# Cross-attention, top-two expert layer, linear attention and quantised gated feed-forward

A Trainium2 kernel in raw Bass, and a series of changes to it. Each change is traced through the code, then its result is given.

The kernel pushes 1024 tokens, in two halves of 512, through a cross-attention step, eight routed experts, a linear-attention step and a quantised gated feed-forward step. Each engine runs its own program, and semaphores alone order one engine against another. The expert stage is 32 units of (expert, half, column block): the tensor engine fills `bank[4 + p % NB]`, the scalar engine applies Gelu, and from unit 8 on the Vector engine multiplies by the gate and the tensor engine accumulates the result into `bank[2 + h]`. Units of experts outside `NATIVE` are also split into a high part by the scalar engine and a low part by the Vector engine. Pool computes reciprocal deviations, low weight parts and the masked `kv` product, while small weight transposes share `bank[0]` and `bank[1]` inside the unit loops.

## The inputs

The reference program's inputs, by name, type and shape:

~~~text
x: float32 [4, 256, 128]
ctx_1024: float32 [4, 64, 128]
g_xattn: float32 [2]
g_ffn: float32 [2]
L0_xattn_Wq: float32 [128, 128]
L0_xattn_bq: float32 [128]
L0_xattn_Wk: float32 [128, 128]
L0_xattn_bk: float32 [128]
L0_xattn_Wv: float32 [128, 128]
L0_xattn_bv: float32 [128]
L0_ffn_router_w: float32 [8, 128]
L0_ffn_w1: float32 [8, 256, 128]
L0_ffn_w2: float32 [8, 128, 256]
L1_xattn_Wq: float32 [128, 128]
L1_xattn_bq: float32 [128]
L1_xattn_Wk: float32 [128, 128]
L1_xattn_bk: float32 [128]
L1_xattn_Wv: float32 [128, 128]
L1_xattn_bv: float32 [128]
L1_xattn_Wp: float32 [128, 128]
L1_xattn_bp: float32 [128]
L1_ffn_w_gate: float32 [384, 128]
L1_ffn_w_up: float32 [384, 128]
L1_ffn_w_down: float32 [128, 384]
~~~

## The kernel

This version passes the check below. Parts that the changes do not touch are left out, as marked.

~~~python
import numpy as np
D = 128
BATCH, SEQ, CTX = 4, 256, 64
TOKENS = BATCH * SEQ
HALVES = 2
HT = TOKENS // HALVES
TILES = HT // D
BPH = BATCH // HALVES
TPB = SEQ // D
EXPERTS = 8
FC = 2
HEADS, HD = 16, 8
INTER = 384
IC = INTER // D
QBLOCK = 32
NBLK = D // QBLOCK
LN_EPS = 1e-5
QMAX = 32767.0
WQMAX = 7.0
QMIN_SCALE = 1e-12
SIG_STEPS = 65536.0
ROUND = 1.5 * 2.0 ** 23
MAGIC = float(0x5F3759DF)
RS = 0.375 ** 0.5
PA = {"wq": 0, "wkT": 128, "wvT": 256, "ctxT": 384, "rwT": 640, "bq": 648, "bk": 649}
PA_COLS = 650
PB = {"wqT": 0, "wkT": 128, "wvT": 256, "wpT": 384}
PB_COLS = 512
ROW = {"bv0": 0, "bq1": 128, "bk1": 256, "bv1": 384, "bp1": 512, "g": 640}
ROW_COLS = 644
G_XATTN0, G_XATTN1, G_FFN0, G_FFN1 = 0, 1, 2, 3
def build(nc, x, packa, packb, rows, experts, lpbq, gates, out):
# ... lines 33 to 37 left out
    ACT = mybir.ActivationFunctionType
    ALU = mybir.AluOpType
    X = mybir.AxisListType.X
    ctx = ExitStack()
    with ctx:
        def sb(name, shape, dt=f32):
            return ctx.enter_context(nc.sbuf_tensor(name, shape, dt))
        def sem(name):
            return ctx.enter_context(nc.semaphore(name))
        bank = [ctx.enter_context(nc.psum_tensor(f"bank{i}", [128, 512], f32)) for i in range(8)]
# ... lines 48 to 57 left out
        def A(name, n):
            return pa[:, PA[name]:PA[name] + n]
        def B(name):
            return pb[:, PB[name]:PB[name] + D]
        def R(name, n=D):
            return row[0:1, ROW[name]:ROW[name] + n]
# ... lines 64 to 84 left out
        NUM, DEN = D, 2 * HEADS
# ... lines 86 to 104 left out
        NT = HALVES * TILES
# ... lines 106 to 116 left out
        NB = 4
# ... lines 118 to 122 left out
        def buffers(t, start, n):
            return [t[:, k * 512:(k + 1) * 512] for k in range(start, start + n)]
        h_hi, h_lo = buffers(high_parts, 0, NB), buffers(low_parts, 0, NB)
        w_hi, w_lo = buffers(we_hi, 0, EXPERTS), buffers(we_lo, 0, EXPERTS)
        def raw(e):
            return wexp[:, e * 512:(e + 1) * 512]
# ... lines 129 to 156 left out
        def third(t, dt=None):
            t = t if dt is None else t.bitcast(dt)
            return t.rearrange("p (c n) -> p c n", c=IC)
# ... lines 160 to 170 left out
        STG = ("x", "g", "u", "p", "o")
# ... lines 172 to 197 left out
        wqk_mm, wqk_ready, kv1_mm, k1_ready, k1_soft = map(
            sem, ("wqk_mm", "wqk_ready", "kv1_mm", "k1_ready", "k1_soft"))
        kv_mm, kv_raw_ready, kv_ready = map(sem, ("kv_mm", "kv_raw_ready", "kv_ready"))
        var_ready, rstd_ready, xn_ready, xT_mm, xT_ready = map(
            sem, ("var_ready", "rstd_ready", "xn_ready", "xT_mm", "xT_ready"))
        s_mm, s_sub, shift_ready, xn_act, pr_ready, prT_mm, prT_ready, pv_mm = map(
            sem, ("s_mm", "s_sub", "shift_ready", "xn_act", "pr_ready", "prT_mm", "prT_ready", "pv_mm"))
# ... lines 205 to 209 left out
        late_in = [sem(f"late_in{e}") for e in range(2)]
        pv_read, y0_ready, late_gated = map(sem, ("pv_read", "y0_ready", "late_gated"))
        rows_in = [sem(f"rows_in{k}") for k in range(4)]
        we_high, we_split, z_ready = map(sem, ("we_high", "we_split", "z_ready"))
        gelu_done, gated, hi_done, lo_done, y_done = map(
            sem, ("gelu_done", "gated", "hi_done", "lo_done", "y_done"))
        yT_ready, yN_mm, x3_ready = map(sem, ("yT_ready", "yN_mm", "x3_ready"))
        q_mm, q_sub, qe_ready, qeT_mm, qeT_ready, inv_ready, qn_ready = map(
            sem, ("q_mm", "q_sub", "qe_ready", "qeT_mm", "qeT_ready", "inv_ready", "qn_ready"))
        nd_mm, ao_ready, aoT_mm, aoT_ready, proj_mm, x4_ready = map(
            sem, ("nd_mm", "ao_ready", "aoT_mm", "aoT_ready", "proj_mm", "x4_ready"))
        x4T_mm, x4T_ready, wb_scale, wb_ready, wT_mm, wT_ready, wT_split = map(
            sem, ("x4T_mm", "x4T_ready", "wb_scale", "wb_ready", "wT_mm", "wT_ready", "wT_split"))
        amax_ready = {k: sem(f"amax_ready_{k}") for k in STG}
        gmax_ready = {k: sem(f"gmax_ready_{k}") for k in STG}
        mul_ready = {k: sem(f"mul_ready_{k}") for k in STG}
        xmax_mm, xmax_ready = map(sem, ("xmax_mm", "xmax_ready"))
        nx_ready, xq_ready, gu_mm, gu_ready, n3_ready = map(
            sem, ("nx_ready", "xq_ready", "gu_mm", "gu_ready", "n3_ready"))
        ng_ready, sg_ready, sq_ready, nu_ready, n4_ready, ohi_ready, olo_ready = map(
            sem, ("ng_ready", "sg_ready", "sq_ready", "nu_ready", "n4_ready", "ohi_ready", "olo_ready"))
        centre_ready, wqc_mm, wqc_ready, q_read = map(sem, ("centre_ready", "wqc_mm", "wqc_ready", "q_read"))
        bias_in = sem("bias_in")
        dn_mm, res_ready, nx_high, ohi_dve, scale_ready = map(
            sem, ("dn_mm", "res_ready", "nx_high", "ohi_dve", "scale_ready"))
        UNITS = EXPERTS * HALVES * FC
        FIRST = HALVES * FC
        LATE = 2
        GATED = LATE * FIRST
        NATIVE = (0, 1, 2, EXPERTS - 1)
        ORDER = [0, 1, 4, 5, 2, 3] + list(range(6, UNITS))
        UNIT = [(u // FIRST, (u // FC) % HALVES, u % FC) for u in ORDER]
        RING = 4
        def split(e):
            return e not in NATIVE
        def split_count(p):
            return sum(split(UNIT[k][0]) for k in range(p + 1))
        def slot_user(p):
            return max((k for k in range(p % NB, p, NB) if split(UNIT[k][0])), default=None)
        def pair_of(p):
            return (p - GATED) // FC
        PAIRS = [UNIT[p][:2] for p in range(GATED, UNITS, FC)]
        def rows_at(k):
            return half(gate_rows[k % RING // HALVES], k % HALVES)
        DVE_TILES = {1: 2, 2: 4, 3: 2, 4: 2, 7: 2, 8: 2}
        def by_act(n):
            return sum(DVE_TILES[k] < TILES for k in DVE_TILES if k <= n)
        def norms_to(n):
            return sum(k <= n for k in DVE_TILES)
        def nd_bank(h, k):
            return bank[6 + h] if k == 0 else bank[h]
        def half(t, h):
            return t[:, h * HT:(h + 1) * HT]
        def tiles(t, h):
            return t[:, h * TILES:(h + 1) * TILES, :]
        def by_head(t):
            return t[:, :].rearrange("p (a c) -> p a c", c=HD)
        block = ctx.enter_context(nc.Block())
        @block.sync
        def _(sp):
# ... lines 270 to 274 left out
            for k in range(2):
                part = slice(k * EXPERTS * 256, (k + 1) * EXPERTS * 256)
                sp.dma_start(wexp[:, part], experts[:, part]).then_inc(exp_in[k], 16)
            sp.dma_start(wq4[:, :, :], lpbq).then_inc(lpbq_in, 16)
# ... lines 279 to 286 left out
            for k in range(HALVES, len(PAIRS)):
                e, h = PAIRS[k]
                if k >= RING:
                    sp.wait_ge(gated, (k - RING + 1) * FC)
                sp.dma_start(rows_at(k), half(gates, h)[e:e + 1, :].broadcast_to([128, HT]))\
                    .then_inc(rows_in[k % RING], 16)
# ... lines 293 to 301 left out
        def _(pool):
            steps = [0]
            def step(ins):
                steps[0] += 1
                ins.then_inc(pool_step, 1)
                return steps[0]
            def link(ins):
                pool.wait_ge(pool_step, step(ins))
            def rstd_of(n):
                pool.wait_ge(var_ready, n)
                h = (n - 1) % HALVES
                pool.tensor_tensor(rstd[:, h, :], var[:, h, :], neg_half[:, :], ALU.pow).then_inc(rstd_ready, 1)
            pool.memset(ones[:, :], 1.0).then_inc(const_ready, 1)
            link(pool.memset(neg_half[:, :], -0.5))
            pool.memset(v1[:, :, D:D + 1], 1.0)
            pool.memset(par_load[:, :], 1.0)
            pool.iota(number[:, :], pattern=[[1, EXPERTS]], base=0, channel_multiplier=0,
                      allow_small_or_imprecise_dtypes=True).then_inc(number_ready, 1)
            pool.wait_ge(const_ready, 1)
            def low_weights(e):
                cols = slice(0, 512 if split(e) else 256)
                pool.wait_ge(we_high, e + 1)
                pool.tensor_tensor(w_lo[e][:, cols], raw(e)[:, cols], w_hi[e][:, cols].bitcast(f32), ALU.subtract)\
                    .then_inc(we_split, 1)
# ... lines 326 to 333 left out
            low_weights(1)
            rstd_of(3)
            rstd_of(4)
            pool.wait_ge(gate_ready, 1)
            low_weights(2)
            low_weights(3)
            pool.wait_ge(gate_ready, 2)
            for e in range(4, EXPERTS):
                low_weights(e)
            for b in range(BATCH):
                pool.tensor_tensor(kv[:, b, D + HEADS:], head_mask[:, :, 0], head_mask[:, :, 0], ALU.mult)
            pool.wait_ge(row_in, 16)
            pool.tensor_tensor(ones_r[:, :], ones[0:1, 0:128], ones[0:1, 0:128], ALU.mult)
            for k, name in ((1, "bp1"),):
                link(pool.tensor_tensor(row_hi[:, k, :], R(name), ones[0:1, 0:128], ALU.mult))
                pool.tensor_tensor(row_lo[:, k, :], R(name), row_hi[:, k, :].bitcast(f32), ALU.subtract)
            pool.drain().then_inc(const_late, 1)
            def low_columns(c):
                pool.wait_ge(wT_ready, c + 1)
                k = slice(IC * c, IC * c + IC)
                pool.tensor_tensor(wT_lo[:, k, :], wT[:, k, :], wT_hi[:, k, :].bitcast(f32), ALU.subtract)\
                    .then_inc(wT_split, 1)
            for c in range(IC):
                low_columns(c)
            mask = head_mask[:, :, 0]
            for k in range(BPH):
                pool.wait_ge(kv_raw_ready, k + 1)
                for h in range(HALVES):
                    b = h * BPH + k
                    pool.tensor_tensor(kv[:, b, 0:D], kv_raw[:, k, h, 0:D],
                                       head_mask[:, :, :].rearrange("p a b -> p (a b)"), ALU.mult)
                    pool.tensor_tensor(kv[:, b, D:D + HEADS], kv_raw[:, k, h, D:D + 1].broadcast_to([128, HEADS]), mask,
                                       ALU.mult)
                rstd_of(5 + k)
            pool.drain().then_inc(kv_ready, 1)
            for h in range(HALVES):
                r = inv[h][:, :, 1, :]
                for t in range(TILES):
                    pool.wait_ge(inv_ready, h * BPH + t // TPB + 1)
                    last = pool.tensor_tensor(by_head(qn[h])[:, t * HEADS:(t + 1) * HEADS, :],
                                              by_head(qe[h])[:, t * HEADS:(t + 1) * HEADS, :],
                                              r[:, t, :].unsqueeze(2).broadcast_to([128, HEADS, HD]), ALU.mult)
                last.then_inc(qn_ready, 1)
            rstd_of(7)
            rstd_of(8)
            pool.partition_all_reduce(par_load[:, 1:2], par_load[:, 0:1], 128, bass.bass_isa.ReduceOp.absmax)
            for k in STG[1:]:
                pool.wait_ge(amax_ready[k], 1)
                pool.partition_all_reduce(gmax[k][:, :], amax1[k][:, :], 128, bass.bass_isa.ReduceOp.absmax)\
                    .then_inc(gmax_ready[k], 1)
        @block.scalar
        def _(act):
            def evac(dst, src, ready, n, done):
                act.wait_ge(ready, n)
                act.activation(dst, src, ACT.Copy).then_inc(done, 1)
            def normalise(src, n):
                h = (n - 1) % HALVES
                if n > 2:
                    act.wait_ge(xT_mm, n - 2)
                act.wait_ge(shift_ready, norms_to(n))
                for t in range(DVE_TILES[n], TILES):
# ... lines 395 to 397 left out
            def high_weights(e):
                cols = slice(0, 512 if split(e) else 256)
                act.wait_ge(exp_in[2 * e // EXPERTS], 16)
                act.activation(w_hi[e][:, cols], raw(e)[:, cols], ACT.Copy).then_inc(we_high, 1)
# ... lines 402 to 406 left out
            act.activation(wqk[:, :], bank[5][:, 0:256], ACT.Copy).then_inc(wqk_ready, 1)
            evac(half(xT, 0), bank[6][:, :], xT_mm, 1, xT_ready)
            act.wait_ge(g_mm, 1)
            act.activation(tg[:, :], bank[2][:, 0:4], ACT.Tanh).then_inc(tg_ready, 1)
            evac(v0[:, :, :].rearrange("p b d -> p (b d)"), bank[3][:, 0:256], v0_mm, 1, v0_ready)
            def exp_scores(h):
                act.wait_ge(s_sub, h + 1)
                act.activation(sc[:, h, :, :], sc[:, h, :, :], ACT.Exp).then_inc(pr_ready, 1)
            def prob_columns(h):
                evac(prT[:, h, :, :].rearrange("p t d -> p (t d)"), bank[3][:, (1 - h) * 256:(2 - h) * 256],
                     prT_mm, h + 1, prT_ready)
# ... lines 418 to 428 left out
            act.wait_ge(k1_soft, 1)
            act.activation(k1e[:, :, :], k1[:, :, :], ACT.Exp).then_inc(k1_soft, 1)
            evac(half(xhi, 0), bank[0][:, :], xT_mm, 3, xhi_ready)
            act.activation(table_load[:, 0:1], row[0:1, 0:1], ACT.Gelu)
            def gelu(p):
                act.wait_ge(z_ready, p + 1)
                if NB <= p < GATED + NB:
                    act.wait_ge(y_done, p - NB + 1)
                elif p >= GATED + NB:
                    act.wait_ge(gated, p - NB - GATED + 1)
                act.activation(ge[p % NB][:, :], bank[4 + p % NB][:, :], ACT.Gelu).then_inc(gelu_done, 1)
            def high(p):
                act.wait_ge(gated, p - GATED + 1)
                if slot_user(p) is not None:
                    act.wait_ge(y_done, slot_user(p) + 1)
                act.activation(h_hi[p % NB][:, :], hm[p % NB][:, :], ACT.Copy).then_inc(hi_done, 1)
            def gate_tanh(h):
                act.wait_ge(dm_ready, h + 1)
                act.activation(ex_[:, h, :], g2_[:, h, :], ACT.Tanh, scale=0.5).then_inc(ex_ready, 1)
            def gate_columns(h):
                act.wait_ge(gateT_mm, h + 1)
                act.activation(half(gateT, h), bank[2 + h][0:EXPERTS, :], ACT.Copy).then_inc(gateT_ready[h], 1)
            def first_expert(h):
                evac(half(y0, h), bank[h][:, :], y_done, ORDER.index(FC * h + FC - 1) + 1, y0_ready)
            def weight_columns(c):
                act.wait_ge(wT_mm, c + 1)
                src = bank[c % 2][:, 0:IC * D].rearrange("p (c d) -> p c d", d=D)
                k = slice(IC * c, IC * c + IC)
                act.activation(wT_hi[:, k, :], src, ACT.Copy)
                act.activation(wT[:, k, :], src, ACT.Copy).then_inc(wT_ready, 1)
# ... lines 459 to 464 left out
            first_expert(0)
            evac(half(xhi, 1), bank[1][:, :], xT_mm, 4, xhi_ready)
            high_weights(3)
            gelu(4)
            gelu(5)
            gate_columns(0)
            high_weights(4)
            gate_tanh(1)
            gelu(6)
            gelu(7)
            first_expert(1)
            gate_columns(1)
            gelu(8)
            gelu(9)
            high_weights(5)
            gelu(10)
            gelu(11)
            high_weights(6)
            high_weights(7)
            for p in range(GATED, UNITS):
                if split(UNIT[p][0]):
                    high(p)
                if GATED + NB <= p + 2 < UNITS:
                    gelu(p + 2)
                if p in (20, 22, 24):
                    weight_columns((p - 20) // 2)
                if p == 19:
                    evac(wqc[:, :], bank[1][:, 0:D], wqc_mm, 1, wqc_ready)
            act.activation(table_load[:, 1:2], row[0:1, 0:1], ACT.Exp)
            for k in range(BPH):
                evac(kv_raw[:, k, :, :].rearrange("p h d -> p (h d)"), bank[2 + k][:, 0:HALVES * (D + 1)],
                     kv_mm, k + 1, kv_raw_ready)
                evac(half(xT, k), bank[6 + k][:, :], xT_mm, 5 + k, xT_ready)
            for h in range(HALVES):
                act.wait_ge(q_sub, h + 1)
                act.activation(qe[h][:, :], qe[h][:, :], ACT.Exp).then_inc(qe_ready, 1)
                evac(qeT[h], bank[4 + h][:, :], qeT_mm, h + 1, qeT_ready)
            for h in range(HALVES):
                evac(aoT[h], bank[4 + h][:, :], aoT_mm, h + 1, aoT_ready)
            act.activation(table_load[:, 0:1], row[0:1, 0:1], ACT.Sigmoid)
            for h in range(HALVES):
                normalise(x4, 7 + h)
            for h in range(HALVES):
                evac(half(x4T, h), bank[4 + h][:, :], x4T_mm, h + 1, x4T_ready)
            act.wait_ge(mul_ready["x"], 1)
            for h in range(HALVES):
                act.wait_ge(xT_mm, 7 + h)
                act.activation(half(nx, h), bank[6 + h][:, :], ACT.Copy, scale=mul["x"][:, :]).then_inc(xq_ready, 1)
            for n in range(IC * HALVES):
                act.wait_ge(gu_mm, n + 1)
                act.activation(half(gq[:, n // HALVES, :], n % HALVES), bank[n][:, :], ACT.Copy)\
# ... lines 516 to 542 left out
        def _(dve):
            steps = [0]
            def step(ins):
                steps[0] += 1
                ins.then_inc(dve_step, 1)
                return steps[0]
            def link(ins):
                dve.wait_ge(dve_step, step(ins))
# ... lines 551 to 558 left out
            dve.wait_ge(ident_ready, 4)
            dve.tensor_scalar(centre[:, :], ident[:, :], -1.0 / D, None, ALU.add).then_inc(centre_ready, 1)
            def statistics(src, h):
                for t in range(TILES):
                    m = step(dve.bn_stats(stats[:, h, t, :], src[:, h * TILES + t, :]))
                dve.wait_ge(dve_step, m)
                for t in range(TILES):
                    m = step(dve.bn_aggr(mv[:, h, t, :], stats[:, h, t, :]))
                dve.wait_ge(dve_step, m)
                dve.tensor_scalar(var[:, h, :], mv[:, h, :, 1], LN_EPS, None, ALU.add).then_inc(var_ready, 1)
            def rstd_of(n):
                h = (n - 1) % HALVES
                v = var[:, h, :]
                dve.wait_ge(var_ready, n)
                link(dve.tensor_scalar(rs_y[0][:, :].bitcast(i32), v.bitcast(i32), -0.5, MAGIC, ALU.mult, ALU.add))
                y0_, y1_ = rs_y[0][:, :], rs_y[1][:, :]
                link(dve.scalar_tensor_tensor(out=rs_v[:, :], in0=y0_, scalar=-0.5, in1=y0_,
                                              op0=ALU.mult, op1=ALU.mult))
                link(dve.tensor_tensor(rs_t[:, :], rs_v[:, :], v, ALU.mult))
                link(dve.scalar_tensor_tensor(out=y1_, in0=rs_t[:, :], scalar=1.5, in1=y0_,
                                              op0=ALU.add, op1=ALU.mult))
                link(dve.tensor_tensor(rs_v[:, :], y1_, y1_, ALU.mult))
                link(dve.scalar_tensor_tensor(out=rs_t[:, :], in0=rs_v[:, :], scalar=RS, in1=v,
                                              op0=ALU.mult, op1=ALU.mult))
                link(dve.scalar_tensor_tensor(out=rs_q[:, :], in0=rs_t[:, :], scalar=-10.0 * RS / 3.0,
                                              in1=rs_t[:, :], op0=ALU.add, op1=ALU.mult))
                dve.scalar_tensor_tensor(out=rstd[:, h, :], in0=rs_q[:, :], scalar=5.0 * RS * RS, in1=y1_,
                                         op0=ALU.add, op1=ALU.mult).then_inc(rstd_ready, 1)
            def normalise(src, n):
                h = (n - 1) % HALVES
# ... lines 589 to 591 left out
                if n > 2:
                    dve.wait_ge(xT_mm, n - 2)
                for t in range(DVE_TILES[n]):
                    last = dve.tensor_scalar(xn[:, h * TILES + t, :], src[:, h * TILES + t, :],
                                             mv[:, h, t, 0:1], rstd[:, h, t:t + 1], ALU.subtract, ALU.mult)
                last.then_inc(xn_ready, 1)
            def blocks(t):
                return t[:, :, :].rearrange("p c (b k) -> p (c b) k", k=QBLOCK)
            def over_block(t):
                return t[:, :].unsqueeze(2).broadcast_to([128, 3 * IC * NBLK, QBLOCK])
# ... lines 602 to 607 left out
            def weight_rounds():
                dve.wait_ge(dve_step, steps[0])
                dve.tensor_tensor(wb_n[:, :, :], blocks(wq4), over_block(wb_r), ALU.mult).then_inc(wb_scale, 1)
            def weight_values():
                dve.wait_ge(wb_scale, 1)
                dve.tensor_tensor(blocks(wb_i), wb_n[:, :, :], over_block(wb_s), ALU.mult).then_inc(wb_ready, 1)
# ... lines 614 to 619 left out
            def probability_sums(h):
                dve.wait_ge(pr_ready, h + 1)
                link(dve.tensor_reduce(ssum[:, h, :], sc[:, h, :, :], X, ALU.add))
                link(dve.reciprocal(smax[:, h, :], ssum[:, h, :]))
                link(dve.tensor_scalar(ssum[:, h, :], smax[:, h, :], tg[:, G_XATTN0:G_XATTN0 + 1], None, ALU.mult))
# ... lines 625 to 635 left out
            def low_tokens(h):
                dve.wait_ge(xhi_ready, h + 1)
                dve.tensor_tensor(half(xlo, h), bank[h][:, :], half(xhi, h).bitcast(f32), ALU.subtract)\
                    .then_inc(xlo_ready, 1)
            def router_tiles(h):
                return (tiles(t, h) for t in (lg_, best_, place_, top1_, top2_, gate_))
            wide_gates = [128, TILES, EXPERTS]
            def over(t):
                return t.broadcast_to(wide_gates)
# ... lines 645 to 663 left out
            def gates_of(h, n):
# ... lines 665 to 673 left out
                link(dve.tensor_tensor(top2, top2, over(g2.unsqueeze(2)), ALU.mult))
                dve.tensor_tensor(gate, top1, top2, ALU.add).then_inc(gate_ready, 1)
            def keys_by_head(t):
                return t[:, :, :].rearrange("p b (a c) -> p (b a) c", c=HD)
            kwide = [128, HALVES * HEADS, HD]
            def keys_less_max():
                dve.wait_ge(k1_ready, 1)
                link(dve.tensor_reduce(k1max[:, :], keys_by_head(k1), X, ALU.max))
                dve.tensor_tensor(keys_by_head(k1), keys_by_head(k1),
                                  k1max[:, :].unsqueeze(2).broadcast_to(kwide), ALU.subtract).then_inc(k1_soft, 1)
            def keys_sum():
                dve.wait_ge(k1_soft, 2)
                step(dve.tensor_reduce(k1sum[:, :], keys_by_head(k1e), X, ALU.add))
# ... lines 687 to 713 left out
            add_attention(1)
            statistics(x2, 1)
            top_values(0)
            normalise(x2, 4)
# ... lines 718 to 725 left out
            def gate_unit(p):
                k = pair_of(p)
                dve.wait_ge(gelu_done, p + 1)
                if UNIT[p][2] == 0:
                    dve.wait_ge(rows_in[k % RING], 16 * (k // RING + 1))
                if p >= GATED + NB:
                    if split(UNIT[p - NB][0]):
                        dve.wait_ge(hi_done, split_count(p - NB))
                    else:
                        dve.wait_ge(y_done, p - NB + 1)
                dve.tensor_tensor(hm[p % NB][:, :], ge[p % NB][:, :], rows_at(k), ALU.mult).then_inc(gated, 1)
            def low(p):
                dve.wait_ge(hi_done, split_count(p))
                if slot_user(p) is not None:
                    dve.wait_ge(y_done, slot_user(p) + 1)
                dve.tensor_tensor(h_lo[p % NB][:, :], hm[p % NB][:, :], h_hi[p % NB][:, :].bitcast(f32),
                                  ALU.subtract).then_inc(lo_done, 1)
            def late_gate(k, h):
                dve.wait_ge(late_in[k], 16)
                if k == 0:
                    dve.wait_ge(y0_ready, h + 1)
                    dve.tensor_tensor(half(y0, h), half(y0, h), half(late_rows[0], h), ALU.mult).then_inc(late_gated, 1)
                else:
                    dve.wait_ge(y_done, GATED)
                    dve.tensor_tensor(half(y1, h), bank[h][:, :], half(late_rows[1], h), ALU.mult)\
                        .then_inc(late_gated, 1)
            def late_sum(h):
                dve.wait_ge(late_gated, LATE * HALVES)
                dve.tensor_tensor(half(y0, h), half(y0, h), half(y1, h), ALU.add).then_inc(late_gated, 1)
            gate_unit(GATED)
            for p in range(GATED, UNITS):
                if p + 1 < UNITS:
                    gate_unit(p + 1)
                if split(UNIT[p][0]):
                    low(p)
                if p == 11:
                    weight_values()
                elif p in (13, 14):
                    late_gate(1, p - 13)
                elif p in (16, 17):
                    late_gate(0, p - 16)
                elif p in (19, 20):
                    late_sum(p - 19)
            def experts_sum(h):
                dve.wait_ge(y_done, UNITS - 2 * (HALVES - 1 - h))
                dve.wait_ge(late_gated, LATE * HALVES + h + 1)
                dve.tensor_tensor(half(yT, h), bank[2 + h][:, :], half(y0, h), ALU.add).then_inc(yT_ready, 1)
            experts_sum(0)
            def add_experts(h):
                dve.wait_ge(yN_mm, h + 1)
                dve.scalar_tensor_tensor(out=tiles(x3, h).rearrange("p t d -> p (t d)"), in0=bank[4 + h][:, :],
                                         scalar=tg[:, G_FFN0:G_FFN0 + 1],
                                         in1=tiles(x2, h).rearrange("p t d -> p (t d)"),
                                         op0=ALU.mult, op1=ALU.add).then_inc(x3_ready, 1)
                dve.wait_ge(x3_ready, h + 1)
            wide = [128, TILES * HEADS, HD]
            def q_values(h):
                dve.wait_ge(bias_in, 16)
                dve.wait_ge(rstd_ready, 5 + h)
                dve.wait_ge(q_mm, h + 1)
                for t in range(TILES):
                    k = slice(t * D, (t + 1) * D)
                    n = dve.scalar_tensor_tensor(out=qe[h][:, k], in0=bank[h][:, k], scalar=rstd[:, h, t:t + 1],
                                                 in1=bq_rows[:, :], op0=ALU.mult, op1=ALU.add)
                n.then_inc(q_read, 1)
            def q_less_max(h):
# ... lines 792 to 795 left out
            def nd(h, k):
                return nd_bank(h, k)[:, 0:TPB * (NUM + DEN)].rearrange("p (t c) -> p t c", c=NUM + DEN)
            def sums_inverted(h):
                for k in range(BPH):
                    dve.wait_ge(nd_mm, h * BPH + k + 1)
                    dve.reciprocal(inv[h][:, k * TPB:(k + 1) * TPB, :, :].rearrange("p t k a -> p t (k a)"),
                                   nd(h, k)[:, :, NUM:]).then_inc(inv_ready, 1)
            def attention(h):
                for t in range(TILES):
                    k = t // TPB
                    dve.wait_ge(inv_ready, h * BPH + k + 1)
                    n = step(dve.tensor_tensor(by_head(ao[h])[:, t * HEADS:(t + 1) * HEADS, :],
                                               nd(h, k)[:, t % TPB, 0:NUM].rearrange("p (a c) -> p a c", c=HD),
                                               inv[h][:, t, 0, :].unsqueeze(2).broadcast_to([128, HEADS, HD]),
                                               ALU.mult))
                return n
            def add_q(h, n):
                dve.wait_ge(dve_step, n)
                dve.wait_ge(qn_ready, h + 1)
                dve.tensor_tensor(ao[h], ao[h], qn[h][:, :], ALU.add).then_inc(ao_ready, 1)
            def add_linear_attention(h):
                dve.wait_ge(proj_mm, h + 1)
                dve.scalar_tensor_tensor(out=tiles(x4, h).rearrange("p t d -> p (t d)"), in0=bank[2 + h][:, :],
                                         scalar=tg[:, G_XATTN1:G_XATTN1 + 1],
                                         in1=tiles(x3, h).rearrange("p t d -> p (t d)"),
                                         op0=ALU.mult, op1=ALU.add).then_inc(x4_ready, 1)
                dve.wait_ge(x4_ready, h + 1)
            add_experts(0)
            experts_sum(1)
            statistics(x3, 0)
            add_experts(1)
            statistics(x3, 1)
            for h in range(HALVES):
                q_values(h)
                q_less_max(h)
            sums_inverted(0)
            add_q(0, attention(0))
            sums_inverted(1)
            add_q(1, attention(1))
            add_linear_attention(0)
            statistics(x4, 0)
            add_linear_attention(1)
            normalise(x4, 7)
            def tokens_max(column, t):
                step(dve.tensor_reduce(amax["x"][:, column:column + 1], t.rearrange("p t d -> p (t d)"),
                                       X, ALU.max, apply_absolute_value=True))
            statistics(x4, 1)
            dve.wait_ge(xn_ready, norms_to(7))
            dve.wait_ge(xn_act, by_act(7))
# ... lines 845 to 850 left out
            def max_over(k, n):
                dve.wait_ge(dve_step, steps[0])
                dve.tensor_reduce(amax1[k][:, :], amax[k][:, 0:n], X, ALU.max).then_inc(amax_ready[k], 1)
# ... lines 854 to 858 left out
            def product_of(out, a, b, n, c=None):
                dve.wait_ge(dve_step, n)
                return step(dve.tensor_scalar(out[:, :], a[:, :], b[:, :], c, ALU.mult,
                                              *(() if c is None else (ALU.mult,))))
            def scaled(out, a, b, n):
                dve.wait_ge(dve_step, n)
                return step(dve.tensor_scalar(out[:, :], a[:, :], b, None, ALU.mult))
# ... lines 866 to 873 left out
            def chunk_max(k, t, c, n):
                dve.wait_ge(dve_step, n)
                step(dve.tensor_reduce(amax[k][:, c:c + 1], t[:, c, :], X, ALU.max, apply_absolute_value=True))
# ... lines 877 to 895 left out
            def sigmoid_steps(c):
                dve.wait_ge(sg_ready, c + 1)
                return step(dve.tensor_scalar(sq[:, c, :], sg[:, c, :], SIG_STEPS, None, ALU.mult))
            def gate_product(c, n):
                if n:
                    dve.wait_ge(dve_step, n)
                return step(dve.tensor_tensor(pg[:, c, :], ng[:, c, :], sq[:, c, :], ALU.mult))
# ... lines 903 to 936 left out
            def gated_up(c):
                return step(dve.tensor_tensor(og[:, c, :], n3[:, c, :], nu[:, c, :], ALU.mult))
# ... lines 939 to 969 left out
            for h in range(HALVES):
                dve.wait_ge(dn_mm, h + 1)
                dve.scalar_tensor_tensor(out=half(res, h), in0=bank[6 + h][:, :], scalar=tscale[:, :],
                                         in1=half(x4T, h), op0=ALU.mult, op1=ALU.add).then_inc(res_ready, 1)
        @block.tensor
        def _(pe):
            mm = pe.matmul
            def keep_warm(b, n):
                for _ in range(n):
                    mm(bank[b][:, 0:256], zero16[:, 0:128], zero16[:, 0:256], start=True, stop=True)
            WARM_XN = {7: (1, 4), 8: (1, 20)}
            def transposes(dst, src, h, which=range(TILES)):
                for t in which:
                    last = pe.transpose(dst[:, t * 128:(t + 1) * 128], src[:, h * TILES + t, :], ident[:, :])
                return last
            def normalised(dst, n):
# ... lines 986 to 990 left out
                if DVE_TILES[n] < TILES:
                    pe.wait_ge(xn_act, by_act(n))
                    last = transposes(dst, xn, h, range(DVE_TILES[n], TILES))
                last.then_inc(xT_mm, 1)
            def three(dst, whi, wlo, xh, xl, start, stop, low_ready=None):
                mm(dst, whi, xh, start=start, stop=False)
# ... lines 997 to 1000 left out
            def bias_rows(dst, k):
                for part in (row_hi, row_lo):
                    mm(dst[:, :], ones_r[:, :], part[:, k, :].unsqueeze(1).broadcast_to([1, TILES, D]),
                       start=(part is row_hi), stop=False)
# ... lines 1005 to 1010 left out
            def score_bias(h):
                b = slice(h * BPH * CTX, (h + 1) * BPH * CTX)
                mm(bank[h][:, 0:TILES * CTX], A("bq", 1).broadcast_to([128, 128]),
                   kT[:, b].unsqueeze(1).broadcast_to([128, TPB, BPH * CTX]), start=True, stop=False)
            def score_products(h):
                s = bank[h][:, 0:TILES * CTX]
                pe.wait_ge(xT_ready, h + 1)
                for t in range(TILES):
                    b = h * BPH + t // TPB
# ... lines 1020 to 1041 left out
            pe.wait_ge(pa_in, 16)
            mm(bank[0][:, 0:256], A("wkT", D), A("ctxT", 256), start=True, stop=True).then_inc(kT_mm, 1)
            keep_warm(7, 5)
            pe.wait_ge(kT_ready, 1)
            mm(bank[5][:, 0:256], A("wq", D), kT[:, :], start=True, stop=True).then_inc(wqk_mm, 1)
            keep_warm(7, 6)
            pe.wait_ge(ident_ready, 4)
            normalised(bank[6], 1)
            pe.wait_ge(const_ready, 1)
            pe.wait_ge(row_in, 16)
            mm(bank[2][:, 0:4], ones[0:1, 0:128], R("g", 4), start=True, stop=True).then_inc(g_mm, 1)
            score_bias(0)
            keep_warm(7, 2)
# ... lines 1055 to 1073 left out
            def z_passes(p, which):
# ... lines 1075 to 1077 left out
                for n in which:
# ... lines 1079 to 1086 left out
                    else:
                        pe.wait_ge(xlo_ready, h + 1)
                        mm(out_, w_hi[e][:, k], half(xlo, h), start=False, stop=True).then_inc(z_ready, 1)
            def z_unit(p):
                z_passes(p, (0, 1, 2))
# ... lines 1092 to 1107 left out
            def y_first(p):
# ... lines 1109 to 1111 left out
                if e > 0 and c == 0:
                    pe.wait_ge(y0_ready, h + 1)
                mm(bank[h][:, :], raw(e)[:, k], ge[p % NB][:, :], start=c == 0, stop=c == FC - 1).then_inc(y_done, 1)
            def y_unit(p):
                e, h, c = UNIT[p]
                k = slice(256 + c * D, 256 + (c + 1) * D)
                start, stop = e == LATE and c == 0, e == EXPERTS - 1 and c == FC - 1
                if start:
                    pe.wait_ge(gateT_ready[h], 1)
                if split(e):
                    pe.wait_ge(hi_done, split_count(p))
                    last = three(bank[2 + h][:, :], w_hi[e][:, k], w_lo[e][:, k], h_hi[p % NB][:, :],
                                 h_lo[p % NB][:, :], start, stop, (lo_done, split_count(p)))
                else:
                    pe.wait_ge(gated, p - GATED + 1)
                    last = mm(bank[2 + h][:, :], raw(e)[:, k], hm[p % NB][:, :], start=start, stop=stop)
                last.then_inc(y_done, 1)
            def weight_columns(c):
                pe.wait_ge(wb_ready, 1)
                pe.wait_ge(late_gated, HALVES)
                if c >= 2:
                    pe.wait_ge(wT_ready, c - 1)
                if c == 1:
                    pe.wait_ge(wqc_ready, 1)
                for k in range(IC):
                    last = pe.transpose(bank[c % 2][:, k * D:(k + 1) * D], wb_i[:, IC * c + k, :], ident[:, :])
                last.then_inc(wT_mm, 1)
            def experts_to_tokens(h):
                pe.wait_ge(yT_ready, h + 1)
                for t in range(TILES):
                    last = pe.transpose(bank[4 + h][:, t * D:(t + 1) * D], half(yT, h)[:, t * D:(t + 1) * D],
                                        ident[:, :])
                last.then_inc(yN_mm, 1)
# ... lines 1145 to 1157 left out
            y_first(0)
            y_first(1)
            normalised(bank[1], 4)
            y_first(2)
            y_first(3)
            gate_columns(0)
            first_pair(4)
            logits(1, (6, 7))
            y_first(4)
            y_first(5)
            z_unit(8)
            gate_columns(1)
            z_unit(9)
            y_first(6)
            y_first(7)
            z_unit(10)
            z_unit(11)
            for p in range(GATED, UNITS):
                if p == UNITS - 1:
                    experts_to_tokens(0)
                y_unit(p)
                if p + NB < UNITS:
                    z_unit(p + NB)
                if p == 16:
                    pe.wait_ge(centre_ready, 1)
                    pe.wait_ge(late_gated, HALVES)
                    mm(bank[1][:, 0:D], centre[:, :], B("wqT"), start=True, stop=True).then_inc(wqc_mm, 1)
                if p in (17, 19, 21):
                    weight_columns((p - 17) // 2)
            def key_products(k):
                pe.wait_ge(k1_soft, 3)
                pe.wait_ge(yT_ready, k + 1)
                rows_ = slice(k * CTX, (k + 1) * CTX)
                for h in range(HALVES):
                    last = mm(bank[2 + k][:, h * (D + 1):(h + 1) * (D + 1)], k1[rows_, h, :], v1[rows_, h, :],
                              start=True, stop=True)
                last.then_inc(kv_mm, 1)
            pe.wait_ge(const_late, 1)
            pe.wait_ge(wT_ready, IC)
            key_products(0)
            pe.wait_ge(x3_ready, 1)
            transposes(bank[6], x3, 0).then_inc(xT_mm, 1)
            experts_to_tokens(1)
            key_products(1)
            pe.wait_ge(x3_ready, HALVES)
            transposes(bank[7], x3, 1).then_inc(xT_mm, 1)
            for h in range(HALVES):
                pe.wait_ge(xT_ready, 3 + h)
                for t in range(TILES):
                    last = mm(bank[h][:, t * D:(t + 1) * D], half(xT, h)[:, t * D:(t + 1) * D], wqc[:, :],
                              start=True, stop=True)
                last.then_inc(q_mm, 1)
            pe.wait_ge(kv_raw_ready, BPH)
            for k in range(HALVES):
                bias_rows(bank[2 + k], 1)
            keep_warm(5, 4)
            for h in range(HALVES):
                pe.wait_ge(qe_ready, h + 1)
                for t in range(TILES):
                    last = pe.transpose(bank[4 + h][:, t * D:(t + 1) * D], qe[h][:, t * D:(t + 1) * D], ident[:, :])
                last.then_inc(qeT_mm, 1)
                keep_warm(5 if h == 0 else 7, 3)
                pe.wait_ge(kv_ready, 1)
                pe.wait_ge(qeT_ready, h + 1)
                for t in range(TILES):
                    at = (t % TPB) * (NUM + DEN)
                    last = mm(nd_bank(h, t // TPB)[:, at:at + NUM + DEN], qeT[h][:, t * D:(t + 1) * D],
                              kv[:, h * BPH + t // TPB, :], start=True, stop=True)
                    if t % TPB == TPB - 1:
                        last.then_inc(nd_mm, 1)
            for h in range(HALVES):
# ... lines 1229 to 1235 left out
                for t in range(TILES):
                    last = mm(bank[2 + h][:, t * D:(t + 1) * D], aoT[h][:, t * D:(t + 1) * D], B("wpT"),
                              start=False, stop=(t == TILES - 1))
                last.then_inc(proj_mm, 1)
# ... lines 1240 to 1255 left out
            for n in range(2 * IC * HALVES):
# ... lines 1257 to 1262 left out
                three(bank[n % (IC * HALVES)][:, :], wT_hi[:, w, :], wT_lo[:, w, :], half(xhi, h), half(xlo, h),
                      True, True, (nx_ready, h + 1)).then_inc(gu_mm, 1)
            pe.wait_ge(n3_ready, IC - 1)
            keep_warm(6, 24)
# ... lines 1267 to 1276 left out
def kernel(**inputs):
# ... lines 1278 to 1281 left out
    def chunks(w):
        return w.reshape(-1, D, w.shape[1]).transpose(1, 0, 2)
# ... lines 1284 to 1298 left out
    args = [nc.dram_tensor(k, v.shape, _mybir.dt.from_np(v.dtype), kind="ExternalInput").ap()
            for k, v in arrays.items()]
    out = nc.dram_tensor("out", (D, TOKENS), _mybir.dt.float32, kind="ExternalOutput").ap()
    gates = nc.dram_tensor("gates", (EXPERTS, TOKENS), _mybir.dt.float32).ap()
# ... lines 1303 to 1306 left out
~~~

## The check

Each version is built for the chip and then run in the instruction-level simulator with its race detector on. The run must end, and the outputs must be finite and agree with the reference within bounds. A version can fail by a data race (a PSUM bank conflict among them), a semaphore race, a deadlock, NaN or inf, wrong values, a read of memory that it has not written, or a refusal by the build. The simulator fills memory that was never written with NaN and refuses most reads of bytes that still belong to an earlier tile.

## Change 1, to the kernel above

~~~diff
--- before.py
+++ after.py
@@ -355,6 +355,8 @@
                     .then_inc(wT_split, 1)
             for c in range(IC):
                 low_columns(c)
+            rstd_of(5)
+            rstd_of(6)
             mask = head_mask[:, :, 0]
             for k in range(BPH):
                 pool.wait_ge(kv_raw_ready, k + 1)
@@ -364,7 +366,6 @@
                                        head_mask[:, :, :].rearrange("p a b -> p (a b)"), ALU.mult)
                     pool.tensor_tensor(kv[:, b, D:D + HEADS], kv_raw[:, k, h, D:D + 1].broadcast_to([128, HEADS]), mask,
                                        ALU.mult)
-                rstd_of(5 + k)
             pool.drain().then_inc(kv_ready, 1)
             for h in range(HALVES):
                 r = inv[h][:, :, 1, :]
@@ -486,15 +487,16 @@
                     high(p)
                 if GATED + NB <= p + 2 < UNITS:
                     gelu(p + 2)
-                if p in (20, 22, 24):
-                    weight_columns((p - 20) // 2)
-                if p == 19:
+                if p in (26, 28, 30):
+                    weight_columns((p - 26) // 2)
+                if p == 23:
                     evac(wqc[:, :], bank[1][:, 0:D], wqc_mm, 1, wqc_ready)
             act.activation(table_load[:, 1:2], row[0:1, 0:1], ACT.Exp)
+            for h in range(HALVES):
+                evac(half(xT, h), bank[6 + h][:, :], xT_mm, 5 + h, xT_ready)
             for k in range(BPH):
                 evac(kv_raw[:, k, :, :].rearrange("p h d -> p (h d)"), bank[2 + k][:, 0:HALVES * (D + 1)],
                      kv_mm, k + 1, kv_raw_ready)
-                evac(half(xT, k), bank[6 + k][:, :], xT_mm, 5 + k, xT_ready)
             for h in range(HALVES):
                 act.wait_ge(q_sub, h + 1)
                 act.activation(qe[h][:, :], qe[h][:, :], ACT.Exp).then_inc(qe_ready, 1)
@@ -1178,27 +1180,26 @@
                 y_unit(p)
                 if p + NB < UNITS:
                     z_unit(p + NB)
-                if p == 16:
+                if p == 22:
                     pe.wait_ge(centre_ready, 1)
                     pe.wait_ge(late_gated, HALVES)
                     mm(bank[1][:, 0:D], centre[:, :], B("wqT"), start=True, stop=True).then_inc(wqc_mm, 1)
-                if p in (17, 19, 21):
-                    weight_columns((p - 17) // 2)
-            def key_products(k):
+                if p in (25, 27, 29):
+                    weight_columns((p - 25) // 2)
+            def key_products():
                 pe.wait_ge(k1_soft, 3)
-                pe.wait_ge(yT_ready, k + 1)
-                rows_ = slice(k * CTX, (k + 1) * CTX)
-                for h in range(HALVES):
-                    last = mm(bank[2 + k][:, h * (D + 1):(h + 1) * (D + 1)], k1[rows_, h, :], v1[rows_, h, :],
-                              start=True, stop=True)
-                last.then_inc(kv_mm, 1)
+                for k in range(BPH):
+                    rows_ = slice(k * CTX, (k + 1) * CTX)
+                    for h in range(HALVES):
+                        last = mm(bank[2 + k][:, h * (D + 1):(h + 1) * (D + 1)], k1[rows_, h, :], v1[rows_, h, :],
+                                  start=True, stop=True)
+                    last.then_inc(kv_mm, 1)
             pe.wait_ge(const_late, 1)
             pe.wait_ge(wT_ready, IC)
-            key_products(0)
+            experts_to_tokens(1)
             pe.wait_ge(x3_ready, 1)
             transposes(bank[6], x3, 0).then_inc(xT_mm, 1)
-            experts_to_tokens(1)
-            key_products(1)
+            key_products()
             pe.wait_ge(x3_ready, HALVES)
             transposes(bank[7], x3, 1).then_inc(xT_mm, 1)
             for h in range(HALVES):
~~~

The change runs `rstd_of(5)` and `rstd_of(6)` before Pool's `kv` loop, moves `wqc` and `weight_columns` later, and regroups `key_products`, `experts_to_tokens(1)` and the `xT` copies. Two things are to be checked: whether `key_products`, without its own `yT_ready` wait, writes `bank[2]` and `bank[3]` only after `experts_sum` has read them, and whether the moved `wqc_mm`, `wqc_ready`, `wT_mm` and `wT_ready` waits form no cycle.

`experts_sum(h)` reads `bank[2 + h]` on the Vector engine and raises `yT_ready` once per half. After the loop the tensor engine issues `experts_to_tokens(1)`, which opens with `pe.wait_ge(yT_ready, h + 1)`, a wait for 2. `key_products()` stands behind that wait in the same program. Both reads are complete before its matmuls write `bank[2]` or `bank[3]`.

The `wqc` matmul at tensor iteration 22 follows `y_unit(22)` and `z_unit(26)`. These need `high(22)` and the bank that `gelu(22)` empties, from scalar iterations 22 and 20; the scalar wait on `wqc_mm` is at 23. `y_unit(22)` also waits for `low(22)`, so the Vector engine has passed `late_gate(1, 1)` at 14. Tensor `weight_columns` at 25, 27 and 29 need `high(25)`, `high(27)` and, for native unit 29, `gelu(29)` from scalar 27. The scalar waits on `wT_mm` are at 26, 28 and 30. In return, call 1 at 27 needs `wqc_ready` from 23, and call 2 at 29 needs `wT_ready` 1 from 26. Inside the loops every wait on these four semaphores points to an earlier iteration, and `high(p)` opens scalar iteration `p`, so no cycle closes.

Verdict: it passes the check.

Result: the version passed the check.

## Change 2, to the kernel above

~~~diff
--- before.py
+++ after.py
@@ -236,8 +236,10 @@
         FIRST = HALVES * FC
         LATE = 2
         GATED = LATE * FIRST
-        NATIVE = (0, 1, 2, EXPERTS - 1)
-        ORDER = [0, 1, 4, 5, 2, 3] + list(range(6, UNITS))
+        NATIVE = (0, 1, 2, EXPERTS - 2, EXPERTS - 1)
+        LAST = UNITS - 2 * FIRST
+        ORDER = [0, 1, 4, 5, 2, 3] + list(range(6, LAST))
+        ORDER += [LAST + e * FIRST + h * FC + c for h in range(HALVES) for e in range(2) for c in range(FC)]
         UNIT = [(u // FIRST, (u // FC) % HALVES, u % FC) for u in ORDER]
         RING = 4
         def split(e):
@@ -752,6 +754,10 @@
             def late_sum(h):
                 dve.wait_ge(late_gated, LATE * HALVES)
                 dve.tensor_tensor(half(y0, h), half(y0, h), half(y1, h), ALU.add).then_inc(late_gated, 1)
+            def experts_sum(h):
+                dve.wait_ge(y_done, UNITS - 2 * FC * (HALVES - 1 - h))
+                dve.wait_ge(late_gated, LATE * HALVES + h + 1)
+                dve.tensor_tensor(half(yT, h), bank[2 + h][:, :], half(y0, h), ALU.add).then_inc(yT_ready, 1)
             gate_unit(GATED)
             for p in range(GATED, UNITS):
                 if p + 1 < UNITS:
@@ -766,11 +772,8 @@
                     late_gate(0, p - 16)
                 elif p in (19, 20):
                     late_sum(p - 19)
-            def experts_sum(h):
-                dve.wait_ge(y_done, UNITS - 2 * (HALVES - 1 - h))
-                dve.wait_ge(late_gated, LATE * HALVES + h + 1)
-                dve.tensor_tensor(half(yT, h), bank[2 + h][:, :], half(y0, h), ALU.add).then_inc(yT_ready, 1)
-            experts_sum(0)
+                elif p == UNITS - 4:
+                    experts_sum(0)
             def add_experts(h):
                 dve.wait_ge(yN_mm, h + 1)
                 dve.scalar_tensor_tensor(out=tiles(x3, h).rearrange("p t d -> p (t d)"), in0=bank[4 + h][:, :],
@@ -1173,7 +1176,7 @@
             z_unit(10)
             z_unit(11)
             for p in range(GATED, UNITS):
-                if p == UNITS - 1:
+                if p == UNITS - 3:
                     experts_to_tokens(0)
                 y_unit(p)
                 if p + NB < UNITS:
~~~

The change makes expert 6 native, orders the last two experts' units by half, and moves `experts_sum(0)` into the Vector unit loop and `experts_to_tokens(0)` to `UNITS - 3` in the tensor loop. Two things are to be checked: whether `y_done` at `UNITS - 4` covers every unit of half 0 accumulated in `bank[2]`, and whether `gelu` has read `bank[4]` for the last time before `experts_to_tokens(0)` writes it.

The new `ORDER` makes units 24 to 27 `(6, 0, 0)`, `(6, 0, 1)`, `(7, 0, 0)`, `(7, 0, 1)`, and gives 28 to 31 to half 1. At Vector iteration 28, `experts_sum(0)` waits for `y_done` 32 - 4 = 28. Each unit raises `y_done` once, and the Trainium skill's page "TensorE: Matmul & The Clock Gate" states that matmuls complete in program order. Units 0 to 27 are then done, unit 27 carries `stop` for `bank[2]`, and the rest write `bank[3]`. Ahead of it in that iteration stands only `gate_unit(29)`, which needs `y_done` 26 for native unit 25. Its `late_gated` threshold of 5 is met by `late_sum(0)` at 19.

`bank[4 + p % NB]` is `bank[4]` for `p` = 28, the last such unit, and the last `z_unit` call is `z_unit(31)` at tensor iteration 27. `gate_unit(28)` waits for `gelu_done` 29 and then raises `gated` to 21. Native `y_unit(28)` waits for `gated` 28 - 8 + 1 = 21. `experts_to_tokens(0)` comes one iteration later, so `gelu(28)` has finished reading.

Verdict: it passes the check.

Result: the version passed the check.

## Change 3, on top of change 1

~~~diff
--- before.py
+++ after.py
@@ -237,7 +237,9 @@
         LATE = 2
         GATED = LATE * FIRST
         NATIVE = (0, 1, 2, EXPERTS - 1)
-        ORDER = [0, 1, 4, 5, 2, 3] + list(range(6, UNITS))
+        LAST = UNITS - 2 * FIRST
+        ORDER = [0, 1, 4, 5, 2, 3] + list(range(6, LAST))
+        ORDER += [LAST + e * FIRST + h * FC + c for h in range(HALVES) for e in range(2) for c in range(FC)]
         UNIT = [(u // FIRST, (u // FC) % HALVES, u % FC) for u in ORDER]
         RING = 4
         def split(e):
@@ -760,16 +762,16 @@
                     gate_unit(p + 1)
                 if split(UNIT[p][0]):
                     low(p)
-                if p == 11:
+                if p == 16:
                     weight_values()
-                elif p in (13, 14):
-                    late_gate(1, p - 13)
-                elif p in (16, 17):
-                    late_gate(0, p - 16)
-                elif p in (19, 20):
-                    late_sum(p - 19)
+                elif p in (18, 19):
+                    late_gate(1, p - 18)
+                elif p in (21, 22):
+                    late_gate(0, p - 21)
+                elif p in (24, 25):
+                    late_sum(p - 24)
             def experts_sum(h):
-                dve.wait_ge(y_done, UNITS - 2 * (HALVES - 1 - h))
+                dve.wait_ge(y_done, UNITS - 2 * FC * (HALVES - 1 - h))
                 dve.wait_ge(late_gated, LATE * HALVES + h + 1)
                 dve.tensor_tensor(half(yT, h), bank[2 + h][:, :], half(y0, h), ALU.add).then_inc(yT_ready, 1)
             experts_sum(0)
@@ -1175,7 +1177,7 @@
             z_unit(10)
             z_unit(11)
             for p in range(GATED, UNITS):
-                if p == UNITS - 1:
+                if p == UNITS - 3:
                     experts_to_tokens(0)
                 y_unit(p)
                 if p + NB < UNITS:
~~~

The change orders the last two experts' units by half, runs `weight_values`, `late_gate` and `late_sum` later on the Vector engine, and issues `experts_to_tokens(0)` at `UNITS - 3`. Two things are to be checked: whether the Vector loop reaches `experts_sum(0)` without needing a unit that the tensor engine issues after its `yT_ready` wait, and whether the later `late_gate` calls precede every `late_gated` wait that depends on them.

The tensor engine stops at 29, before `y_unit(29)`, with units 0 to 28 issued, so `y_done` can reach 29. The Vector engine must finish its loop before `experts_sum(0)`. There `low(28)` and `low(29)` have `slot_user` 24 and 25 and need `y_done` 25 and 26; `gate_unit(30)` and `gate_unit(31)` follow native units 26 and 27 and need 27 and 28. `experts_sum(0)` itself needs 28. From the scalar engine they need `high(29)` and `gelu(31)`, both at iteration 29, with `z_unit(31)` issued at tensor 27. The scalar wait for the third `wT_mm` is at 30, behind both. Nothing needs `y_unit(29)`.

`late_gate(1, 0)` and `late_gate(1, 1)` now stand at Vector 18 and 19. The tensor engine's first wait for `late_gated` 2 follows `y_unit(22)`, whose `lo_done` wait already requires `low(22)`. `weight_values` at 16 likewise precedes the `wb_ready` wait at 25. `late_gate(0, h)` at 21 and 22 gives `late_sum` its count of 4, and `late_sum` at 24 and 25 gives `experts_sum` its 5 and 6.

Verdict: it passes the check.

Result: the version passed the check.

## Change 4, on top of change 2

~~~diff
--- before.py
+++ after.py
@@ -357,6 +357,8 @@
                     .then_inc(wT_split, 1)
             for c in range(IC):
                 low_columns(c)
+            rstd_of(5)
+            rstd_of(6)
             mask = head_mask[:, :, 0]
             for k in range(BPH):
                 pool.wait_ge(kv_raw_ready, k + 1)
@@ -366,7 +368,6 @@
                                        head_mask[:, :, :].rearrange("p a b -> p (a b)"), ALU.mult)
                     pool.tensor_tensor(kv[:, b, D:D + HEADS], kv_raw[:, k, h, D:D + 1].broadcast_to([128, HEADS]), mask,
                                        ALU.mult)
-                rstd_of(5 + k)
             pool.drain().then_inc(kv_ready, 1)
             for h in range(HALVES):
                 r = inv[h][:, :, 1, :]
@@ -493,10 +494,11 @@
                 if p == 19:
                     evac(wqc[:, :], bank[1][:, 0:D], wqc_mm, 1, wqc_ready)
             act.activation(table_load[:, 1:2], row[0:1, 0:1], ACT.Exp)
+            for h in range(HALVES):
+                evac(half(xT, h), bank[6 + h][:, :], xT_mm, 5 + h, xT_ready)
             for k in range(BPH):
                 evac(kv_raw[:, k, :, :].rearrange("p h d -> p (h d)"), bank[2 + k][:, 0:HALVES * (D + 1)],
                      kv_mm, k + 1, kv_raw_ready)
-                evac(half(xT, k), bank[6 + k][:, :], xT_mm, 5 + k, xT_ready)
             for h in range(HALVES):
                 act.wait_ge(q_sub, h + 1)
                 act.activation(qe[h][:, :], qe[h][:, :], ACT.Exp).then_inc(qe_ready, 1)
@@ -824,8 +826,8 @@
                                          op0=ALU.mult, op1=ALU.add).then_inc(x4_ready, 1)
                 dve.wait_ge(x4_ready, h + 1)
             add_experts(0)
+            statistics(x3, 0)
             experts_sum(1)
-            statistics(x3, 0)
             add_experts(1)
             statistics(x3, 1)
             for h in range(HALVES):
@@ -1187,21 +1189,20 @@
                     mm(bank[1][:, 0:D], centre[:, :], B("wqT"), start=True, stop=True).then_inc(wqc_mm, 1)
                 if p in (17, 19, 21):
                     weight_columns((p - 17) // 2)
-            def key_products(k):
+            def key_products():
                 pe.wait_ge(k1_soft, 3)
-                pe.wait_ge(yT_ready, k + 1)
-                rows_ = slice(k * CTX, (k + 1) * CTX)
-                for h in range(HALVES):
-                    last = mm(bank[2 + k][:, h * (D + 1):(h + 1) * (D + 1)], k1[rows_, h, :], v1[rows_, h, :],
-                              start=True, stop=True)
-                last.then_inc(kv_mm, 1)
+                for k in range(BPH):
+                    rows_ = slice(k * CTX, (k + 1) * CTX)
+                    for h in range(HALVES):
+                        last = mm(bank[2 + k][:, h * (D + 1):(h + 1) * (D + 1)], k1[rows_, h, :], v1[rows_, h, :],
+                                  start=True, stop=True)
+                    last.then_inc(kv_mm, 1)
             pe.wait_ge(const_late, 1)
             pe.wait_ge(wT_ready, IC)
-            key_products(0)
+            experts_to_tokens(1)
             pe.wait_ge(x3_ready, 1)
             transposes(bank[6], x3, 0).then_inc(xT_mm, 1)
-            experts_to_tokens(1)
-            key_products(1)
+            key_products()
             pe.wait_ge(x3_ready, HALVES)
             transposes(bank[7], x3, 1).then_inc(xT_mm, 1)
             for h in range(HALVES):
~~~

The change runs both `rstd_of` calls before Pool's `kv` loop, groups the `xT` copies and `key_products`, issues `experts_to_tokens(1)` earlier, and puts `statistics(x3, 0)` before `experts_sum(1)`. Two things are to be checked: whether both halves of `experts_sum` have read `bank[2]` and `bank[3]` before `key_products` writes them, and whether `var_ready` can reach 6 without anything that Pool's `kv` loop produces.

`experts_sum(0)` reads `bank[2]` at Vector iteration 28 and `experts_sum(1)` reads `bank[3]` after the loop; each raises `yT_ready` by one. On the tensor engine `experts_to_tokens(1)` waits for `yT_ready` 2 and stands ahead of `key_products()`. When that wait passes, both reads have completed, so the matmuls into `bank[2]` and `bank[3]` meet no reader.

`var_ready` 5 comes from `statistics(x3, 0)`, behind `add_experts(0)`, whose `yN_mm` 1 is raised by `experts_to_tokens(0)` at tensor iteration 29. `var_ready` 6 comes from `statistics(x3, 1)`, behind `experts_sum(1)` and `add_experts(1)`. The first needs `y_done` 32 and `late_gated` 6; the second needs `yN_mm` 2 from `experts_to_tokens(1)`. That call waits for `const_late`, raised by Pool before `low_columns`, for `wT_ready` 3 from the scalar loop, and for `yT_ready` 2. Pool's `kv` loop supplies `kv` and, after it, `kv_ready`, which the tensor engine first awaits behind the `q_mm` matmuls. `rstd_of(5)` and `rstd_of(6)` can therefore both finish before that loop starts.

Verdict: it passes the check.

Result: the version passed the check.

## Change 5, on top of change 1

~~~diff
--- before.py
+++ after.py
@@ -487,9 +487,9 @@
                     high(p)
                 if GATED + NB <= p + 2 < UNITS:
                     gelu(p + 2)
-                if p in (26, 28, 30):
-                    weight_columns((p - 26) // 2)
-                if p == 23:
+                if p in (23, 25, 27):
+                    weight_columns((p - 23) // 2)
+                if p == 22:
                     evac(wqc[:, :], bank[1][:, 0:D], wqc_mm, 1, wqc_ready)
             act.activation(table_load[:, 1:2], row[0:1, 0:1], ACT.Exp)
             for h in range(HALVES):
@@ -1180,12 +1180,12 @@
                 y_unit(p)
                 if p + NB < UNITS:
                     z_unit(p + NB)
-                if p == 22:
+                if p == 21:
                     pe.wait_ge(centre_ready, 1)
                     pe.wait_ge(late_gated, HALVES)
                     mm(bank[1][:, 0:D], centre[:, :], B("wqT"), start=True, stop=True).then_inc(wqc_mm, 1)
-                if p in (25, 27, 29):
-                    weight_columns((p - 25) // 2)
+                if p in (22, 24, 26):
+                    weight_columns((p - 22) // 2)
             def key_products():
                 pe.wait_ge(k1_soft, 3)
                 for k in range(BPH):
~~~

The change issues the `wqc` matmul at 21 and the tensor engine's `weight_columns` at 22, 24 and 26, with their scalar-engine copies at 22 and at 23, 25 and 27. Two things are to be checked: whether each scalar-engine wait on `wqc_mm` or `wT_mm` follows every `high` and `gelu` that its matmul needs, and whether `bank[0]` and `bank[1]` are copied out before `weight_columns` reuses them.

The `wqc` matmul follows `y_unit(21)` and `z_unit(25)`, which need `high(21)` and the bank that `gelu(21)` empties, from scalar iterations 21 and 19; the scalar wait on `wqc_mm` is at 22. Tensor `weight_columns` at 22, 24 and 26 follow units needing `high(22)`, `high(24)` and `high(26)`. The `z_unit` calls there refill banks emptied by `gelu(22)`, `gelu(24)` and `gelu(26)`, at scalar 20, 22 and 24. The scalar waits on `wT_mm` stand at 23, 25 and 27, behind all of these.

`weight_columns(c)` writes `bank[c % 2]`. The earlier contents were read by `late_gate(1, h)`, counted by `late_gated` 2. Call 1 takes `bank[1]` and waits for `wqc_ready`, raised by the `wqc` copy at scalar 22. Call 2 retakes `bank[0]` at 26 and waits for `wT_ready` 1, raised by the second of call 0's two copies at scalar 23. The Trainium skill's page "PSUM — Partial Sum Buffer" states that ScalarE's queue is strict FIFO, so the first copy is over too. Both banks are empty when rewritten.

Verdict: it passes the check.

Result: the version passed the check.

## Change 6, on top of change 4

~~~diff
--- before.py
+++ after.py
@@ -368,6 +368,7 @@
                                        head_mask[:, :, :].rearrange("p a b -> p (a b)"), ALU.mult)
                     pool.tensor_tensor(kv[:, b, D:D + HEADS], kv_raw[:, k, h, D:D + 1].broadcast_to([128, HEADS]), mask,
                                        ALU.mult)
+                rstd_of(5 + k)
             pool.drain().then_inc(kv_ready, 1)
             for h in range(HALVES):
                 r = inv[h][:, :, 1, :]
~~~

The change adds `rstd_of(5 + k)` to each pass of Pool's `kv` loop, keeping the calls to `rstd_of(5)` and `rstd_of(6)` ahead of that loop. Two things are to be checked: whether every write of `rstd` is ordered against the reads in `q_values`, and whether each later `rstd_ready` threshold is reached only once the `rstd` values that its waiter reads are written.

`rstd_of(5)` and `rstd_of(6)` ahead of the loop write both halves of `rstd`, which satisfies the `5 + h` wait in `q_values(h)`. `q_values(0)` then needs `q_mm` 1 and reads `rstd[:, h, t:t + 1]`. Those `q_mm` matmuls stand before `pe.wait_ge(kv_raw_ready, BPH)`, so Pool's loop does not hold the read back. In pass `k` = 0 Pool waits for `kv_raw_ready` 1, issues four products and calls `rstd_of(5)` again, with `var_ready` 5 long met. The newest Vector event Pool has waited for is `var_ready` 6 from `statistics(x3, 1)`, which precedes `q_values(0)`. The second write of `rstd[:, 0, :]` is unordered against that read: a data race.

`var` is next rewritten after `kv_ready`, so the repeat stores equal bits and this overlap alone would not harm a chip.

The counts hold a second fault. The repeats raise `rstd_ready` by two before `rstd_of(7)` and `rstd_of(8)`, so counts 7 and 8 no longer stand for `x4`'s values. `x4` is computed after `q_values`, so the race comes first.

Verdict: it fails with a data race.

Result: the version failed with a data race.

~~~text
RaceCondition: Single-core race (core 0)
WRITE(rstd) without proper synchronization with prior op READ(rstd) which is DVE instruction #207, but this WRITE is only synchronized with DVE instructions through #206.
Prior Instruction I-888 : DVE TensorScalarPtr wait:S[q_mm]>=1 out=[dt.float32@q_exp_set:[[1024, 128], [1, 128]]] in=[dt.float32@bank0_set:[[512, 128], [1, 128]], dt.float32@rstd_set:[[8, 128], [1, 1]], dt.float32@bq_rows_set:[[128, 128], [1, 128]]] op0=AluOpType.mult reverse0=False op1=AluOpType.add reverse1=False apply_transpose=False is_tensor_scalar_addr=False is_scalar_tensor_tensor=True is_tensor_tensor_scan=False negate_second_output=False 
[cut]
~~~

## Change 7, on top of change 5

~~~diff
--- before.py
+++ after.py
@@ -237,7 +237,9 @@
         LATE = 2
         GATED = LATE * FIRST
         NATIVE = (0, 1, 2, EXPERTS - 1)
-        ORDER = [0, 1, 4, 5, 2, 3] + list(range(6, UNITS))
+        LAST = UNITS - 2 * FIRST
+        ORDER = [0, 1, 4, 5, 2, 3] + list(range(6, LAST))
+        ORDER += [LAST + e * FIRST + h * FC + c for h in range(HALVES) for e in range(2) for c in range(FC)]
         UNIT = [(u // FIRST, (u // FC) % HALVES, u % FC) for u in ORDER]
         RING = 4
         def split(e):
@@ -769,7 +771,7 @@
                 elif p in (19, 20):
                     late_sum(p - 19)
             def experts_sum(h):
-                dve.wait_ge(y_done, UNITS - 2 * (HALVES - 1 - h))
+                dve.wait_ge(y_done, UNITS - 2 * FC * (HALVES - 1 - h))
                 dve.wait_ge(late_gated, LATE * HALVES + h + 1)
                 dve.tensor_tensor(half(yT, h), bank[2 + h][:, :], half(y0, h), ALU.add).then_inc(yT_ready, 1)
             experts_sum(0)
@@ -1175,17 +1177,17 @@
             z_unit(10)
             z_unit(11)
             for p in range(GATED, UNITS):
-                if p == UNITS - 1:
+                if p == UNITS - 3:
                     experts_to_tokens(0)
                 y_unit(p)
                 if p + NB < UNITS:
                     z_unit(p + NB)
-                if p == 21:
+                if p == 18:
                     pe.wait_ge(centre_ready, 1)
                     pe.wait_ge(late_gated, HALVES)
                     mm(bank[1][:, 0:D], centre[:, :], B("wqT"), start=True, stop=True).then_inc(wqc_mm, 1)
-                if p in (22, 24, 26):
-                    weight_columns((p - 22) // 2)
+                if p in (19, 21, 23):
+                    weight_columns((p - 19) // 2)
             def key_products():
                 pe.wait_ge(k1_soft, 3)
                 for k in range(BPH):
~~~

The change orders the last two experts' units by half, issues `experts_to_tokens(0)` at `UNITS - 3`, and moves the `wqc` matmul to 18 and `weight_columns` to 19, 21 and 23, leaving the scalar-engine copies in place. Two things are to be checked: whether the scalar engine can raise `wqc_ready` and `wT_ready` while the tensor engine waits for them, and whether `experts_sum(0)` covers exactly half 0's finished units.

The tensor engine waits for `wqc_ready` at 21, after `y_unit(21)` and `z_unit(25)`; the scalar copy stands at 22. Ahead of it are `high(22)`, needing `y_done` 19 and `gated` 15, and `gelu(24)`, needing `z_unit(24)` from tensor 20. `gate_unit(22)`, which supplies that `gated`, needs `gelu(22)` from scalar 20. `wqc_mm` rose at 18, so the copy runs. The wait for `wT_ready` 1 at tensor 23 needs scalar 23: `high(23)`, with `y_done` 20 and `gated` 16, and `gelu(25)`, with `z_unit(25)` from tensor 21. `wT_mm` 1 rose at 19. Neither path needs work queued behind the wait.

`ORDER` gives units 24 to 27 to half 0 and 28 to 31 to half 1. `experts_sum(0)` waits for `y_done` 28, so unit 27 has closed `bank[2]`. The tensor engine stops at 29 with 29 units issued. Before the sum, `low(28)`, `low(29)`, `gate_unit(30)` and `gate_unit(31)` need `y_done` 25, 26, 27 and 28, and the scalar engine supplies `high(29)` and `gelu(31)` at 29. The sum is reached.

Verdict: it passes the check.

Result: the version passed the check.
